# A change to a kernel

A Trainium2 kernel in raw Bass. Each change is traced through the code before it is run; then its result is given, and at the end why.

## The inputs

The reference program's inputs, by name, type and shape:

~~~text
x: float32 [32, 256, 256]
adj: float32 [256, 256]
L0_gnn_w3_w: float32 [256, 512]
L0_gnn_w3_b: float32 [256]
L0_gnn_u3_w: float32 [256, 256]
L0_gnn_u3_b: float32 [256]
L0_gnn_w4_w: float32 [256, 512]
L0_gnn_w4_b: float32 [256]
L0_gnn_w5_w: float32 [256, 512]
L0_gnn_w5_b: float32 [256]
L0_gnn_u5_w: float32 [256, 256]
L0_gnn_u5_b: float32 [256]
L1_gnn_Wq: float32 [256, 256]
L1_gnn_Wk: float32 [256, 256]
L1_gnn_Wv: float32 [256, 256]
L2_gnn_weight: float32 [256, 256]
L2_gnn_bias: float32 [256]
L3_gnn_weight: float32 [256, 256]
L3_gnn_bias: float32 [256]
~~~

## The kernel

This version passes the check below. Parts that the changes do not touch are left out, as marked.

~~~python
from contextlib import ExitStack
import concourse.bass as bass
from concourse import mybir
P = 128
F32 = mybir.dt.float32
F32R = mybir.dt.float32r
ALU = mybir.AluOpType
ACT = mybir.ActivationFunctionType
AX = mybir.AxisListType
EPS = 1e-5
TINY = 1.1754944e-38
class Split:
    def __init__(self, hi, lo):
        self.hi, self.lo = hi, lo
class State:
    def __init__(self, sb, sem, name, full, by_graph):
        self.feat = sb(f"{name}_feat", full)
        self.feat_hi, self.feat_lo = sb(f"{name}_feat_hi", full, F32R), sb(f"{name}_feat_lo", full, F32R)
        self.node_hi, self.node_lo = sb(f"{name}_node_hi", by_graph, F32R), sb(f"{name}_node_lo", by_graph, F32R)
        self.s_feat = sem(f"{name}_s_feat")
        self.s_feat_hi, self.s_feat_lo = sem(f"{name}_s_feat_hi"), sem(f"{name}_s_feat_lo")
        self.s_turned = sem(f"{name}_s_turned")
        self.s_blocks, self.s_moved = sem(f"{name}_s_blocks"), sem(f"{name}_s_moved")
        self.s_node_hi, self.s_node_lo = sem(f"{name}_s_node_hi"), sem(f"{name}_s_node_lo")
# ... lines 25 to 27 left out
        self.ps0, self.ps1 = psum(f"{name}_ps0", full), psum(f"{name}_ps1", full)
# ... lines 29 to 49 left out
class Layers:
    def __init__(self, sb, sem, name, lane, per_graph, input_t, s_input_t, pair_before, sum_split, normed, result, v,
                 rel_split, sq_sum):
        self.ps0, self.ps1 = lane.ps0, lane.ps1
# ... lines 54 to 56 left out
        self.sum_t = lane.cand
        self.sum_hi, self.sum_lo = sum_split
        self.normed = normed
        self.result = result
        self.x_hi, self.x_lo = per_graph(lane.a_hi), per_graph(lane.a_lo)
        self.y_hi, self.y_lo = per_graph(lane.rh_hi), per_graph(lane.rh_lo)
        self.v_hi, self.v_lo = v
        self.rel, self.rel_sq = per_graph(lane.gate), per_graph(lane.z)
        self.rel_hi, self.rel_lo = rel_split
        self.sq_sum = sq_sum
        G, N = sq_sum.shape[1:]
        C = N // P
        self.stats = sb(name + "_stats", [P, G, C, 6])
        self.moments = sb(name + "_moments", [P, G, C, 2])
        self.pad = sb(name + "_pad", [P, G])
        self.var_eps = sb(name + "_var_eps", [P, G, C])
        self.rstd = sb(name + "_rstd", [P, G, C])
        self.inv_var = sb(name + "_inv_var", [P, G, C])
        self.std = sb(name + "_std", [P, G, C])
        self.norm_sq = sb(name + "_norm_sq", [P, G, C])
        self.norm_inv = sb(name + "_norm_inv", [P, G, C])
        self.s_residual = sem(name + "_layer_residual")
        self.s_sum_t = sem(name + "_layer_sum_t")
        self.s_sum_hi = sem(name + "_layer_sum_hi")
        self.s_sum_lo = sem(name + "_layer_sum_lo")
        self.s_sum_turned = sem(name + "_layer_sum_turned")
        self.s_inv_var = sem(name + "_layer_inv_var")
        self.s_std = sem(name + "_layer_std")
        self.s_sum = sem(name + "_layer_sum")
        self.s_stats = sem(name + "_layer_stats")
        self.s_moments = sem(name + "_layer_moments")
        self.s_var = sem(name + "_layer_var")
        self.s_rstd = sem(name + "_layer_rstd")
        self.s_normed = sem(name + "_layer_normed")
# ... lines 91 to 93 left out
        self.s_v = sem(name + "_layer_v")
        self.s_v_hi = sem(name + "_layer_v_hi")
        self.s_v_lo = sem(name + "_layer_v_lo")
        self.s_rel = sem(name + "_layer_rel")
        self.s_masked = sem(name + "_layer_masked")
# ... lines 99 to 113 left out
def build(nc, x, adj, w3_w, w3_b, u3_w, u3_b, w4_w, w4_b, w5_w, w5_b, u5_w, u5_b, wq, wk, wv,
          l2_w, l2_b, l3_w, l3_b, out):
    B, N, D = x.shape
    C = N // P
    G = 2
    T = G * N
    PAIRS = B // G
    assert N == D and C == 2 and T == 512
    LAST = PAIRS - 1
# ... lines 123 to 126 left out
    with ExitStack() as ctx:
        def sb(name, shape, dt=F32):
            return ctx.enter_context(nc.sbuf_tensor(name, shape, dt))
        def sem(name):
            return ctx.enter_context(nc.semaphore(name))
        def split_matrix(name):
            return Split(sb(name + "_hi", [P, C, D], F32R), sb(name + "_lo", [P, C, D], F32R))
# ... lines 134 to 145 left out
        adj_nat = sb("adj_nat", [P, C, N])
# ... lines 147 to 161 left out
        def psum(name, shape):
            return ctx.enter_context(nc.psum_tensor(name, shape, F32))
# ... lines 164 to 166 left out
        back = Lane(sb, psum, sem, "b", state_b, [P, C, T])
        def per_graph(t):
            return t[:].rearrange("p c (k n) -> p c k n", k=C)
        def quarters(t):
            return t[:].rearrange("p c (u n) -> p (c u) n", u=2)
        state_f.blocks, state_f.moved = quarters(front.gate), quarters(front.z)
# ... lines 173 to 177 left out
        def nodes(name, dt=F32):
            return sb(name, [P, G, C, D], dt)
        main = Layers(sb, sem, "b", back, per_graph, input_t, s_input_t, 0,
                      (sb("sum_hi", [P, C, T], F32R), sb("sum_lo", [P, C, T], F32R)), nodes("normed"), nodes("result"),
                      (nodes("v_hi", F32R), nodes("v_lo", F32R)), (nodes("rel_hi", F32R), nodes("rel_lo", F32R)),
                      sb("sq_sum", [P, G, N]))
        last_pair = Layers(sb, sem, "f", front, per_graph, x_front[:].rearrange("p g c d -> p g (c d)"), s_input_t, LAST,
                           (state_b.feat_hi, state_b.feat_lo), per_graph(state_f.feat), per_graph(front.gate),
                           (per_graph(state_f.feat_hi), per_graph(state_f.feat_lo)), (state_f.node_hi, state_f.node_lo),
                           front.cand[:, 0, :].rearrange("p (g n) -> p g n", g=G))
        w3_nat, w4_nat, w5_nat = back.gate[:], back.z[:], back.kept[:]
        flat = lambda t: t[:].rearrange("p g c d -> p (g c) d")
        halves = lambda t: (t[:, 0].rearrange("p (c d) -> p c d", c=C), t[:, 1].rearrange("p (c d) -> p c d", c=C))
        u3_nat, u5_nat = halves(back.cand)
# ... lines 192 to 195 left out
        s_stored = sem("s_stored")
# ... lines 197 to 202 left out
        def upto(n, k=1):
            return 2 * n + k + 1
        def ln(q, j, g):
            return 8 * q + 2 * j + g + 1
        def conv(q, j, g=1):
            return 4 * q + 2 * j + g + 1
        prepared = [adjT, u3T, w4T, w34T, w5T, u5T, wvT, wqk, norm_adjT]
        def prep_bank(i):
            ps = (back.ps0, back.ps1)[i // 2 % 2]
            return ps[:, i % 2, :].rearrange("p (c n) -> p c n", c=C)
        def later(n):
            return not (isinstance(n, int) and n == 0)
        block = ctx.enter_context(nc.Block())
        @block.sync
        def _(sp):
            def rows(w):
                return w.rearrange("(c p) d -> p c d", p=P)
# ... lines 220 to 225 left out
            sp.dma_start(u5_nat, rows(u5_w)).then_inc(s_load["u5"], 16)
            sp.dma_start(wv_nat, rows(wv)).then_inc(s_load["v"], 16)
            sp.dma_start(wq_nat, rows(wq)).then_inc(s_load["qk"], 16)
            sp.dma_start(wk_nat, rows(wk)).then_inc(s_load["qk"], 16)
            sp.dma_start(w2_nat, rows(l2_w)).then_inc(s_load["l23"], 16)
            sp.dma_start(w3s_nat, rows(l3_w)).then_inc(s_load["l23"], 16)
            def load_front(p):
                if not later(p - 1):
                    sp.wait_ge(s_in_turned, upto(0))
                sp.wait_ge(state_f.s_node_lo, upto(2 * p - 2))
                sp.dma_start(x_front[:], x_pairs[p]).then_inc(s_x_front, 16)
            def load_blocks(p):
                if later(p - 1):
                    sp.wait_ge(state_f.s_feat, upto(2 * p - 2))
                for b in range(4):
                    sp.dma_start(x_blocks[32 * b:32 * b + 32].rearrange("k c (r i) -> k c r i", i=32),
                                 x_turnable[p, b]).then_inc(s_x_blocks, 16)
            def keep_input(p):
                sp.wait_ge(state_f.s_feat, upto(2 * p))
                if later(p):
                    sp.wait_ge(main.s_residual, upto(p - 1))
                sp.dma_start(input_t[:], state_f.feat[:]).then_inc(s_input_t, 16)
            def keep_last_input():
                sp.wait_ge(state_f.s_feat, upto(2 * LAST))
                sp.wait_ge(state_f.s_node_lo, upto(2 * LAST))
                sp.dma_start(last_pair.input_t, state_f.feat[:]).then_inc(s_input_t, 16)
            def move_blocks(S, turn):
                sp.wait_ge(S.s_blocks, 2 * turn)
                for a in range(4):
                    for b in range(4):
                        sp.dma_start(S.moved[32 * a:32 * a + 32, b],
                                     S.blocks[32 * b:32 * b + 32, a]).then_inc(S.s_moved, 16)
            def store(Y, q):
                sp.wait_ge(Y.s_normed, ln(q, 3, 1))
                sp.dma_start(out_pairs[q + Y.pair_before], Y.result[:]).then_inc(s_stored, 16)
            load_front(1)
            load_blocks(1)
            keep_input(0)
            with sp.Fori(1, LAST) as p:
                load_front(p + 1)
                load_blocks(p + 1)
                keep_input(p)
                move_blocks(state_f, p)
                store(main, p - 1)
            keep_last_input()
            store(main, LAST - 1)
            store(last_pair, 0)
            sp.wait_ge(s_stored, 16 * PAIRS)
        @block.gpsimd
        def _(pool):
            pool.memset(ident[:], 0.0).then_inc(s_consts, 1)
            pool.memset(ones[:], 1.0).then_inc(s_consts, 1)
            pool.memset(neg_half[:], -0.5).then_inc(s_consts, 1)
            pool.memset(eps[:], EPS).then_inc(s_consts, 1)
            pool.wait_ge(s_consts, 4)
            pool.affine_select(out=ident[:], in_=ident[:], compare_op=ALU.not_equal, fill=1.0, base=0,
                               pattern=[[-1, P]], channel_multiplier=1).then_inc(s_consts, 1)
            def inverse_std(Y, q, j, g):
                pool.wait_ge(Y.s_moments, ln(q, j, g))
                pool.tensor_tensor(Y.var_eps[:, g], Y.moments[:, g, :, 1], eps[:], ALU.add).then_inc(Y.s_var, 1)
                pool.wait_ge(Y.s_var, ln(q, j, g))
                pool.tensor_tensor(Y.rstd[:, g], Y.var_eps[:, g], neg_half[:], ALU.pow).then_inc(Y.s_rstd, 1)
                if j == 0:
                    pool.wait_ge(Y.s_rstd, ln(q, 0, g))
                    pool.tensor_tensor(Y.inv_var[:, g], Y.rstd[:, g], Y.rstd[:, g], ALU.mult).then_inc(Y.s_inv_var, 1)
                    pool.tensor_tensor(Y.std[:, g], Y.var_eps[:, g], Y.rstd[:, g], ALU.mult).then_inc(Y.s_std, 1)
            def inverse_norm(Y, q, g):
                pool.wait_ge(Y.s_norm_sq, upto(q, g))
                pool.tensor_tensor(Y.norm_inv[:, g], Y.norm_sq[:, g], neg_half[:], ALU.pow).then_inc(Y.s_norm_inv, 1)
            def body(q):
                for k in range(2):
                    inverse_std(main, q, 0, k)
                for k in range(2):
                    inverse_norm(main, q, k)
                for k in range(2):
                    inverse_std(main, q, 1, k)
                for k in range(2):
                    inverse_std(main, q, 2, k)
                for k in range(2):
                    inverse_std(main, q, 3, k)
# ... lines 306 to 336 left out
        def _(pe):
            def product(bank, stationary, moving, start=True, stop=True):
                terms = [(s, m) for (sh, sl), (mh, ml) in zip(stationary, moving)
                         for s, m in ((sh, mh), (sh, ml), (sl, mh))]
                for i, (s, m) in enumerate(terms):
                    last = pe.matmul(bank, s, m, start=start and i == 0, stop=stop and i == len(terms) - 1,
                                     skip_group_check=True)
                return last
            def columns(m, k):
                return [(m.hi[:, c, k * P:(k + 1) * P], m.lo[:, c, k * P:(k + 1) * P]) for c in range(C)]
            def whole(m):
                return [(m.hi[:, c, :], m.lo[:, c, :]) for c in range(C)]
            def graph_columns(hi, lo, g, k):
                return [(hi[:, g, c, k * P:(k + 1) * P], lo[:, g, c, k * P:(k + 1) * P]) for c in range(C)]
            def graph_whole(hi, lo, g):
                return [(hi[:, g, c, :], lo[:, g, c, :]) for c in range(C)]
            def turn_matrix(i, src):
                bank = prep_bank(i)
                for k in range(C):
                    for c in range(C):
                        last = pe.transpose(bank[:, k, c * P:(c + 1) * P], src[:, c, k * P:(k + 1) * P], ident[:])
                last.then_inc(s_prep, 1)
            def query_key_matrix():
                bank = prep_bank(7)
                for k in range(C):
                    for c in range(C):
                        last = pe.matmul(bank[:, k, :], wq_nat[:, c, k * P:(k + 1) * P], wk_nat[:, c, :],
                                         start=c == 0, stop=c == C - 1)
                last.then_inc(s_prep, 1)
            def turn_first(k):
                pe.wait_ge(s_x_front, 16)
                for g in range(G):
                    for c in range(C):
                        last = pe.transpose(front.ps0[:, k, g * N + c * P:g * N + (c + 1) * P],
                                            x_front[:, g, c, k * P:(k + 1) * P], ident[:])
                last.then_inc(s_in_turned, 1)
            def mix(L, n, k, pair=None):
                S = L.state
                pe.wait_ge(S.s_node_lo, upto(n))
                if L is back and later(n):
                    pe.wait_ge(main.s_ax_lo, conv(n - 1, 1, k))
                if pair is not None and later(pair):
                    pe.wait_ge(state_b.s_node_lo, upto(pair - 1, k))
                for g in range(G):
                    last = product(L.ps1[:, k, g * N:(g + 1) * N],
                                   graph_columns(S.node_hi, S.node_lo, g, k), whole(adjT))
                last.then_inc(L.s_mixed, 1)
            def base(L, n, k, pair=None):
                S = L.state
                if pair is not None:
                    pe.wait_ge(front.s_z, upto(n - 1, k))
                pe.wait_ge(S.s_feat_lo, upto(n))
                if L is back and later(n):
                    pe.wait_ge(main.s_normed, ln(n - 1, 3, k))
                product(L.ps0[:, k], columns(u3T, k),
                        [(S.feat_hi[:, c], S.feat_lo[:, c]) for c in range(C)], stop=False).then_inc(L.s_base, 1)
            def mixed(L):
                return [(L.a_hi[:, c], L.a_lo[:, c]) for c in range(C)]
            def reset(L, n, k):
                pe.wait_ge(L.s_a_lo, upto(n))
                product(L.ps0[:, k], columns(w4T, k), mixed(L), start=False).then_inc(L.s_reset, 1)
            def update(L, n, k):
                pe.wait_ge(L.s_r, upto(n, k))
                product(L.ps0[:, k], columns(w34T, k), mixed(L), start=False).then_inc(L.s_update, 1)
            def candidate_mixed(L, n, k):
                pe.wait_ge(L.s_a_lo, upto(n))
                product(L.ps1[:, k], columns(w5T, k), mixed(L), stop=False)
            def candidate_reset(L, n, k):
                pe.wait_ge(L.s_rh_lo, upto(n))
                product(L.ps1[:, k], columns(u5T, k), [(L.rh_hi[:, c], L.rh_lo[:, c]) for c in range(C)],
                        start=False).then_inc(L.s_cand, 1)
            def turn(ps1, g, feat, done):
                for c in range(C):
                    for k in range(C):
                        last = pe.transpose(ps1[:, g, c * D + k * P:c * D + (k + 1) * P],
                                            feat[:, k, g * N + c * P:g * N + (c + 1) * P], ident[:])
                last.then_inc(done, 1)
            def turn_h(S, v, g):
                pe.wait_ge(S.s_feat, upto(v))
                turn(front.ps1, g, S.feat, S.s_turned)
            def turn_sum(Y, q, g):
                pe.wait_ge(Y.s_sum_t, upto(q))
                turn(Y.ps1, g, Y.sum_t, Y.s_sum_turned)
            def sum_whole(Y, g):
                return [(Y.sum_hi[:, c, g * N:(g + 1) * N], Y.sum_lo[:, c, g * N:(g + 1) * N]) for c in range(C)]
            def sum_columns(Y, g, k):
                at = g * N + k * P
                return [(Y.sum_hi[:, c, at:at + P], Y.sum_lo[:, c, at:at + P]) for c in range(C)]
            def keys(Y, q, g):
                pe.wait_ge(Y.s_sum_lo, upto(q))
                for k in range(C):
                    last = product(Y.ps0[:, g, k * N:(k + 1) * N], columns(wqk, k), sum_whole(Y, g))
                last.then_inc(Y.s_y, 1)
            def values(Y, q, g):
                pe.wait_ge(Y.s_sum_lo, upto(q))
                pe.wait_ge(Y.s_normed, ln(q, 0, g))
                for c in range(C):
                    last = product(Y.ps1[:, g, c * D:(c + 1) * D], sum_columns(Y, g, c), whole(wvT))
                last.then_inc(Y.s_v, 1)
            def relate(Y, q, g):
                pe.wait_ge(Y.s_y_lo, upto(q, g))
                for c in range(C):
                    last = product(Y.ps0[:, g, c * N:(c + 1) * N], sum_columns(Y, g, c),
                                   graph_whole(Y.y_hi, Y.y_lo, g))
                last.then_inc(Y.s_rel, 1)
            def sum_squares(Y, q, g):
                pe.wait_ge(Y.s_v_lo, upto(q, g))
                pe.wait_ge(Y.s_sq_sum, upto(q, g))
                for c in range(C):
                    last = pe.matmul(Y.ps1[:, g, 2 * c:2 * c + 2], Y.sq_sum[:, g, c * P:(c + 1) * P], ones[:],
                                     start=True, stop=True, skip_group_check=True)
                last.then_inc(Y.s_norm, 1)
            def attend(Y, q, g):
                pe.wait_ge(Y.s_v_lo, upto(q, g))
                pe.wait_ge(Y.s_rel_lo, upto(q, g))
                for c in range(C):
                    last = product(Y.ps0[:, g, c * D:(c + 1) * D], graph_columns(Y.rel_hi, Y.rel_lo, g, c),
                                   graph_whole(Y.v_hi, Y.v_lo, g), start=c == 0)
                last.then_inc(Y.s_attended, 1)
            def mix_nodes(Y, q, j, g):
                pe.wait_ge(Y.s_x_lo, conv(q, j, g))
                if j == 0:
                    pe.wait_ge(Y.s_norm_sq, upto(q, g))
                for k in range(C):
                    last = product(Y.ps1[:, g, k * N:(k + 1) * N], graph_columns(Y.x_hi, Y.x_lo, g, k),
                                   whole((adjT, norm_adjT)[j]))
                last.then_inc(Y.s_ax, 1)
            def convolve(Y, q, j, g):
                pe.wait_ge(Y.s_filled, conv(q, j, g))
                pe.wait_ge(Y.s_ax_lo, conv(q, j, g))
                for c in range(C):
                    last = product(Y.ps0[:, g, c * D:(c + 1) * D], graph_columns(Y.y_hi, Y.y_lo, g, c),
                                   whole((w2s, w3s)[j]), start=False)
                last.then_inc(Y.s_conv, 1)
            def body(p, q):
# ... lines 472 to 485 left out
                for k in range(2):
                    base(front, 2 * p, k, p)
                reset(front, 2 * p, 0)
                turn_sum(main, q, 0)
                reset(front, 2 * p, 1)
                turn_sum(main, q, 1)
                update(front, 2 * p, 0)
                candidate_mixed(front, 2 * p, 0)
                keys(main, q, 0)
# ... lines 495 to 529 left out
            def finish():
# ... lines 531 to 586 left out
                keys(main, LAST - 1, 1)
                for k in range(2):
                    turn_sum(last_pair, 0, k)
                values(main, LAST - 1, 0)
                keys(last_pair, 0, 0)
                relate(main, LAST - 1, 1)
                sum_squares(main, LAST - 1, 0)
                relate(last_pair, 0, 0)
                attend(main, LAST - 1, 0)
                values(last_pair, 0, 0)
                keys(last_pair, 0, 1)
                values(last_pair, 0, 1)
                sum_squares(last_pair, 0, 0)
                values(main, LAST - 1, 1)
                attend(last_pair, 0, 0)
                sum_squares(main, LAST - 1, 1)
                relate(last_pair, 0, 1)
# ... lines 604 to 681 left out
        def _(act):
            def copy(dst, src):
                return act.activation(dst, src, ACT.Copy)
# ... lines 685 to 687 left out
            def prep_hi(i):
                act.wait_ge(s_prep, i + 1)
                copy(prepared[i].hi[:], prep_bank(i)).then_inc(s_prep_hi, 1)
            def input_nodes_hi(p, g):
                act.wait_ge(s_x_front, 16 * p + 16)
                if later(p):
                    act.wait_ge(front.s_mixed, upto(2 * p - 1))
                copy(state_f.node_hi[:, g], x_front[:, g]).then_inc(state_f.s_node_hi, 1)
            def first_hi(k):
                act.wait_ge(s_in_turned, upto(0, k))
                copy(state_f.feat_hi[:, k], front.ps0[:, k]).then_inc(state_f.s_feat_hi, 1)
                copy(state_f.feat[:, k], front.ps0[:, k]).then_inc(state_f.s_feat, 1)
            def input_hi(p, k):
                act.wait_ge(front.s_base, upto(2 * p - 1))
                feat_hi(state_f, 2 * p, k)
            def a_hi(L, n, k):
                act.wait_ge(L.s_mixed, upto(n, k))
                copy(L.a_hi[:, k], L.ps1[:, k]).then_inc(L.s_a_hi, 1)
            def reset_gate(L, n, k):
                act.wait_ge(L.s_reset, upto(n, k))
                act.activation(L.gate[:, k], L.ps0[:, k], ACT.Sigmoid, bias=bias_r[:, k:k + 1]).then_inc(L.s_r, 1)
            def rh_hi(L, n, k):
                act.wait_ge(L.s_rh, upto(n, k))
                copy(L.rh_hi[:, k], L.gate[:, k]).then_inc(L.s_rh_hi, 1)
            def update_gate(L, n, k):
                act.wait_ge(L.s_update, upto(n, k))
                act.activation(L.z[:, k], L.ps0[:, k], ACT.Sigmoid, bias=bias_z[:, k:k + 1]).then_inc(L.s_z, 1)
            def candidate(L, n, k):
                act.wait_ge(L.s_cand, upto(n, k))
                act.activation(L.cand[:, k], L.ps1[:, k], ACT.Tanh, bias=bias_c[:, k:k + 1]).then_inc(L.s_tanh, 1)
            def feat_hi(S, v, k):
                act.wait_ge(S.s_feat, upto(v, k))
                if S is state_b and later(v):
                    act.wait_ge(back.s_base, upto(v - 1))
                copy(S.feat_hi[:, k], S.feat[:, k]).then_inc(S.s_feat_hi, 1)
            def node_hi(S, v, g, turned):
                act.wait_ge(S.s_turned, turned)
                if S is state_b and later(v):
                    act.wait_ge(back.s_mixed, upto(v - 1))
                copy(S.node_hi[:, g].rearrange("p c d -> p (c d)"), front.ps1[:, g]).then_inc(S.s_node_hi, 1)
            def moved_hi(S, v, g, turn):
                act.wait_ge(S.s_moved, 256 * turn)
                if S is state_b and later(v):
                    act.wait_ge(back.s_mixed, upto(v - 1))
                rows = S.moved[:, :, g * P:(g + 1) * P].rearrange("p q (u i) -> p u q i", i=32)
                copy(S.node_hi[:, g].rearrange("p h (c q i) -> p (h c) q i", q=4, i=32), rows).then_inc(S.s_node_hi, 1)
            def graph_hi(dst, src, ready, count, g, done):
                act.wait_ge(ready, count)
                copy(dst[:, g].rearrange("p c n -> p (c n)"), src).then_inc(done, 1)
            def sum_hi(Y, q, k):
                act.wait_ge(Y.s_sum_t, upto(q, k))
                copy(Y.sum_hi[:, k], Y.sum_t[:, k]).then_inc(Y.s_sum_hi, 1)
            def keys_hi(Y, q, g):
                graph_hi(Y.y_hi, Y.ps0[:, g], Y.s_y, upto(q, g), g, Y.s_y_hi)
            def values_hi(Y, q, g):
                graph_hi(Y.v_hi, Y.ps1[:, g], Y.s_v, upto(q, g), g, Y.s_v_hi)
            def relation_hi(Y, q, g):
                act.wait_ge(Y.s_masked, upto(q, g))
                copy(Y.rel_hi[:, g], Y.rel[:, g]).then_inc(Y.s_rel_hi, 1)
            def relation_squares(Y, q, g):
                act.wait_ge(Y.s_masked, upto(q, g))
                act.wait_ge(Y.s_std, upto(q, g))
                for c in range(C):
                    last = act.activation(Y.rel_sq[:, g, c], Y.rel[:, g, c], ACT.Square, scale=Y.std[:, g, c:c + 1])
                last.then_inc(Y.s_rel_sq, 1)
            def conv_x_hi(Y, q, j, g):
                act.wait_ge(Y.s_normed, ln(q, j + 1, g))
                copy(Y.x_hi[:, g], Y.normed[:, g]).then_inc(Y.s_x_hi, 1)
            def conv_ax_hi(Y, q, j, g):
                graph_hi(Y.y_hi, Y.ps1[:, g], Y.s_ax, conv(q, j, g), g, Y.s_ax_hi)
# ... lines 758 to 955 left out
        def _(dve):
            def full(t):
                return t.bitcast(F32)
            def prep_lo(i, src):
                dve.wait_ge(s_prep_hi, i + 1)
                m = (prepared + [w2s, w3s])[i]
                dve.tensor_tensor(m.lo[:], src, full(m.hi[:]), ALU.subtract).then_inc(s_prep_lo, 1)
            def sum_halves(w, name):
                dve.wait_ge(s_load[name], 16)
                dve.tensor_tensor(w[:, :, 0:D], w[:, :, 0:D], w[:, :, D:2 * D], ALU.add).then_inc(s_halves, 1)
            def update_minus_reset():
                dve.wait_ge(s_halves, 2)
                dve.tensor_tensor(w3_nat[:, :, 0:D], w3_nat[:, :, 0:D], w4_nat[:, :, 0:D],
                                  ALU.subtract).then_inc(s_halves, 1)
# ... lines 970 to 982 left out
            def a_lo(L, n, k):
                dve.wait_ge(L.s_a_hi, upto(n, k))
                dve.tensor_tensor(L.a_lo[:, k], L.ps1[:, k], full(L.a_hi[:, k]), ALU.subtract).then_inc(L.s_a_lo, 1)
            def reset_h(L, n, k):
                dve.wait_ge(L.state.s_feat, upto(n, k))
                dve.wait_ge(L.s_r, upto(n, k))
                dve.tensor_tensor(L.gate[:, k], L.gate[:, k], L.state.feat[:, k], ALU.mult).then_inc(L.s_rh, 1)
            def rh_lo(L, n, k):
                dve.wait_ge(L.s_rh_hi, upto(n, k))
                dve.tensor_tensor(L.rh_lo[:, k], L.gate[:, k], full(L.rh_hi[:, k]), ALU.subtract).then_inc(L.s_rh_lo, 1)
            def keep(L, n, k):
                dve.wait_ge(L.state.s_feat, upto(n, k))
                dve.wait_ge(L.s_z, upto(n, k))
                dve.scalar_tensor_tensor(L.kept[:, k], L.z[:, k], 1.0, L.state.feat[:, k], ALU.subtract,
                                         ALU.mult).then_inc(L.s_kept, 1)
            def candidate_part(L, n, k):
                dve.wait_ge(L.s_tanh, upto(n, k))
                dve.tensor_tensor(L.cand[:, k], L.z[:, k], L.cand[:, k], ALU.mult).then_inc(L.s_zc, 1)
            def new_h(L, n, k, dst, done):
                dve.wait_ge(L.s_kept, upto(n, k))
                dve.wait_ge(L.s_zc, upto(n, k))
                dve.tensor_tensor(dst[:, k], L.cand[:, k], L.kept[:, k], ALU.subtract).then_inc(done, 1)
            def first_h(p, k):
                dve.wait_ge(s_input_t, 16 * p + 16)
                new_h(front, 2 * p, k, state_f.feat, state_f.s_feat)
            def residual(Y, L, q, n, k):
                dve.wait_ge(L.s_kept, upto(n, k))
                dve.wait_ge(Y.s_input_t, 16 * (q + Y.pair_before) + 16)
                dve.tensor_tensor(Y.kept[:, k], Y.kept[:, k], Y.input_t[:, k], ALU.subtract).then_inc(Y.s_residual, 1)
            def new_sum(Y, q, n, k):
                dve.wait_ge(Y.s_residual, upto(q, k))
                dve.wait_ge(Y.s_zc, upto(n, k))
                dve.tensor_tensor(Y.sum_t[:, k], Y.zc[:, k], Y.kept[:, k], ALU.subtract).then_inc(Y.s_sum_t, 1)
            def hand_over_h(p, k):
                if later(p):
                    dve.wait_ge(back.s_kept, upto(p - 1, k))
                new_h(front, 2 * p + 1, k, state_b.feat, state_b.s_feat)
            def feat_lo(S, v, k):
                dve.wait_ge(S.s_feat_hi, upto(v, k))
                dve.tensor_tensor(S.feat_lo[:, k], S.feat[:, k], full(S.feat_hi[:, k]),
                                  ALU.subtract).then_inc(S.s_feat_lo, 1)
            def node_lo(S, v, g):
                dve.wait_ge(S.s_node_hi, upto(v, g))
                dve.tensor_tensor(S.node_lo[:, g], front.ps1[:, g].rearrange("p (c d) -> p c d", c=C),
                                  full(S.node_hi[:, g]), ALU.subtract).then_inc(S.s_node_lo, 1)
            def turn_state(S, v, c):
                dve.wait_ge(S.s_feat, upto(v, c))
                out = S.blocks.rearrange("p q (u c i) -> p u q c i", c=C, i=32)[:, :, :, c]
                dve.transpose(out, S.feat[:, c].rearrange("p (u q i) -> p u q i", q=4, i=32)).then_inc(S.s_blocks, 1)
            def moved_lo(S, v, g):
                dve.wait_ge(S.s_node_hi, upto(v, g))
                rows = S.moved[:, :, g * P:(g + 1) * P].rearrange("p q (u i) -> p u q i", i=32)
                def cells(t):
                    return t[:, g].rearrange("p h (c q i) -> p (h c) q i", q=4, i=32)
                dve.tensor_tensor(cells(S.node_lo), rows, full(cells(S.node_hi)), ALU.subtract).then_inc(S.s_node_lo, 1)
            def input_nodes_lo(p, g):
                dve.wait_ge(state_f.s_node_hi, upto(2 * p, g))
                dve.tensor_tensor(state_f.node_lo[:, g], x_front[:, g], full(state_f.node_hi[:, g]),
                                  ALU.subtract).then_inc(state_f.s_node_lo, 1)
            def turn_blocks(p, k):
                dve.wait_ge(s_x_blocks, 64 * p)
                dve.transpose(state_f.feat[:, k], x_blocks[:, k]).then_inc(state_f.s_feat, 1)
            def input_lo(p, k):
                feat_lo(state_f, 2 * p, k)
            def layer_sum(Y, j, g, c):
                if j == 1:
                    return Y.normed[:, g, c]
                return (Y.ps1 if j == 0 else Y.ps0)[:, g, c * D:(c + 1) * D]
            def stats_of(Y, q, j, g):
                if j == 0:
                    dve.wait_ge(Y.s_sum_turned, upto(q, g))
                elif j == 1:
                    dve.wait_ge(Y.s_sum, upto(q, g))
                else:
                    dve.wait_ge(Y.s_conv, conv(q, j - 2, g))
                for c in range(C):
                    last = dve.bn_stats(Y.stats[:, g, c], layer_sum(Y, j, g, c))
                last.then_inc(Y.s_stats, 1)
            def moments_of(Y, q, j, g):
                dve.wait_ge(Y.s_stats, ln(q, j, g))
                dve.memset(Y.pad[:, g:g + 1], 0.0)
                for c in range(C):
                    last = dve.bn_aggr(Y.moments[:, g, c], Y.stats[:, g, c])
                last.then_inc(Y.s_moments, 1)
            def normalise(Y, q, j, g):
                dve.wait_ge(Y.s_rstd, ln(q, j, g))
                dst = Y.result if j == 3 else Y.normed
                if j == 3 and later(q):
                    dve.wait_ge(s_stored, 16 * q)
                for c in range(C):
                    last = dve.tensor_scalar(dst[:, g, c], layer_sum(Y, j, g, c), Y.moments[:, g, c, 0:1],
                                             Y.rstd[:, g, c:c + 1], ALU.subtract, ALU.mult)
                last.then_inc(Y.s_normed, 1)
            def graph_bank(ps, g):
                return ps[:, g].rearrange("p (c d) -> p c d", c=C)
            def sum_attended(Y, q, g):
                dve.wait_ge(Y.s_norm_inv, upto(q, g))
                dve.wait_ge(Y.s_attended, upto(q, g))
                for c in range(C):
                    last = dve.scalar_tensor_tensor(Y.normed[:, g, c], Y.ps0[:, g, c * D:(c + 1) * D],
                                                    Y.norm_inv[:, g, c:c + 1], Y.normed[:, g, c], ALU.mult, ALU.add)
                last.then_inc(Y.s_sum, 1)
            def fill(Y, q, j, g):
                dve.wait_ge(Y.s_normed, ln(q, j + 1, g))
                dve.tensor_tensor(graph_bank(Y.ps0, g), Y.normed[:, g], bias_out[:, j], ALU.add).then_inc(Y.s_filled, 1)
            def graph_lo(lo, hi, src, ready, count, g, done):
                dve.wait_ge(ready, count)
                dve.tensor_tensor(lo[:, g], src, full(hi[:, g]), ALU.subtract).then_inc(done, 1)
            def sum_lo(Y, q, k):
                dve.wait_ge(Y.s_sum_hi, upto(q, k))
                dve.tensor_tensor(Y.sum_lo[:, k], Y.sum_t[:, k], full(Y.sum_hi[:, k]), ALU.subtract).then_inc(Y.s_sum_lo, 1)
            def keys_lo(Y, q, g):
                graph_lo(Y.y_lo, Y.y_hi, graph_bank(Y.ps0, g), Y.s_y_hi, upto(q, g), g, Y.s_y_lo)
            def values_lo(Y, q, g):
                graph_lo(Y.v_lo, Y.v_hi, graph_bank(Y.ps1, g), Y.s_v_hi, upto(q, g), g, Y.s_v_lo)
            def mask(Y, q, g):
                dve.wait_ge(Y.s_rel, upto(q, g))
                dve.wait_ge(Y.s_inv_var, upto(q, g))
                for c in range(C):
                    last = dve.scalar_tensor_tensor(Y.rel[:, g, c], Y.ps0[:, g, c * N:(c + 1) * N],
                                                    Y.inv_var[:, g, c:c + 1], adj_nat[:, c], ALU.mult, ALU.mult)
                last.then_inc(Y.s_masked, 1)
            def relation_lo(Y, q, g):
                graph_lo(Y.rel_lo, Y.rel_hi, Y.rel[:, g], Y.s_rel_hi, upto(q, g), g, Y.s_rel_lo)
            def squares_sum(Y, q, g):
                dve.wait_ge(Y.s_rel_sq, upto(q, g))
                dve.tensor_tensor(Y.sq_sum[:, g], Y.rel_sq[:, g, 0], Y.rel_sq[:, g, 1], ALU.add).then_inc(Y.s_sq_sum, 1)
            def norms(Y, q, g):
                dve.wait_ge(Y.s_norm, upto(q, g))
                dve.tensor_copy(Y.norm_sq[:, g], Y.ps1[:, g, 0:2 * C:2]).then_inc(Y.s_norm_sq, 1)
            def conv_x_lo(Y, q, j, g):
                graph_lo(Y.x_lo, Y.x_hi, Y.normed[:, g], Y.s_x_hi, conv(q, j, g), g, Y.s_x_lo)
            def conv_ax_lo(Y, q, j, g):
                graph_lo(Y.y_lo, Y.y_hi, graph_bank(Y.ps1, g), Y.s_ax_hi, conv(q, j, g), g, Y.s_ax_lo)
            def body(p, q):
# ... lines 1118 to 1131 left out
                candidate_part(back, q, 0)
                input_lo(p, 1)
                new_sum(main, q, q, 0)
                for k in range(2):
                    a_lo(front, 2 * p, k)
                residual(main, back, q, q, 1)
                candidate_part(back, q, 1)
                new_sum(main, q, q, 1)
                reset_h(front, 2 * p, 0)
                sum_lo(main, q, 0)
                stats_of(main, q, 0, 0)
                sum_lo(main, q, 1)
# ... lines 1144 to 1223 left out
            def finish():
# ... lines 1225 to 1275 left out
                a_lo(front, 2 * LAST + 2, 0)
                new_sum(main, LAST - 1, LAST - 1, 1)
                a_lo(front, 2 * LAST + 2, 1)
                stats_of(main, LAST - 1, 0, 0)
                sum_lo(main, LAST - 1, 0)
                reset_h(front, 2 * LAST + 2, 0)
                sum_lo(main, LAST - 1, 1)
                moments_of(main, LAST - 1, 0, 0)
                stats_of(main, LAST - 1, 0, 1)
                reset_h(front, 2 * LAST + 2, 1)
                moments_of(main, LAST - 1, 0, 1)
                rh_lo(front, 2 * LAST + 2, 0)
                normalise(main, LAST - 1, 0, 0)
                rh_lo(front, 2 * LAST + 2, 1)
                normalise(main, LAST - 1, 0, 1)
                keep(front, 2 * LAST + 2, 0)
                residual(last_pair, front, 0, 2 * LAST + 2, 0)
                keep(front, 2 * LAST + 2, 1)
# ... lines 1294 to 1298 left out
                sum_lo(last_pair, 0, 0)
                new_sum(last_pair, 0, 2 * LAST + 2, 1)
                mask(main, LAST - 1, 0)
                stats_of(last_pair, 0, 0, 0)
                sum_lo(last_pair, 0, 1)
                keys_lo(main, LAST - 1, 1)
                stats_of(last_pair, 0, 0, 1)
                moments_of(last_pair, 0, 0, 0)
                squares_sum(main, LAST - 1, 0)
                values_lo(main, LAST - 1, 0)
                keys_lo(last_pair, 0, 0)
                relation_lo(main, LAST - 1, 0)
                norms(main, LAST - 1, 0)
                normalise(last_pair, 0, 0, 0)
                moments_of(last_pair, 0, 0, 1)
                mask(main, LAST - 1, 1)
                mask(last_pair, 0, 0)
                normalise(last_pair, 0, 0, 1)
                sum_attended(main, LAST - 1, 0)
                squares_sum(last_pair, 0, 0)
                stats_of(main, LAST - 1, 1, 0)
# ... lines 1320 to 1468 left out
_INS = ["x", "adj", "L0_gnn_w3_w", "L0_gnn_w3_b", "L0_gnn_u3_w", "L0_gnn_u3_b", "L0_gnn_w4_w", "L0_gnn_w4_b",
        "L0_gnn_w5_w", "L0_gnn_w5_b", "L0_gnn_u5_w", "L0_gnn_u5_b", "L1_gnn_Wq", "L1_gnn_Wk", "L1_gnn_Wv",
        "L2_gnn_weight", "L2_gnn_bias", "L3_gnn_weight", "L3_gnn_bias"]
def kernel(**inputs):
# ... lines 1473 to 1477 left out
    for name in _INS:
        a = _np.ascontiguousarray(inputs[name])
        arrays[f"in_{name}"] = a
        args.append(nc.dram_tensor(f"in_{name}", a.shape, mybir.dt.from_np(a.dtype), kind="ExternalInput").ap())
    shape = inputs["x"].shape
    args.append(nc.dram_tensor("out_0", shape, F32, kind="ExternalOutput").ap())
# ... lines 1484 to 1487 left out
~~~

## The check

Each version is built for the chip and then run in the instruction-level simulator with its race detector on. The run must end, and the outputs must be finite and agree with the reference within bounds. A version can fail by a data race, a semaphore race, a deadlock, NaN or inf, wrong values, a read of memory that it has not written, or a refusal by the build. The simulator fills memory that was never written with NaN and refuses most reads of bytes that still belong to an earlier tile. The race detector takes semaphore waits and drains, with what follows from them, as order. Queue order serves between TensorE's matmuls and transposes, except in the row-tile case below; on another engine it does not order a compute instruction's write after an earlier compute instruction's read, whatever the distance. It also counts as data races, when nothing orders them, two engines on one PSUM bank and 32-partition quadrant, reads included; two matmuls from different row tiles of one tiling mode into one bank and quadrant; and two Pool instructions in which different Q7 cores both read or both write the same 16 partitions, the cores being counted from each operand's start partition. A wait on an engine's compute instruction covers its earlier compute instructions. Most reads of SBUF or PSUM bytes last written under another tensor's name are refused, padding included.

## Change 1, to the kernel above

~~~diff
--- before.py
+++ after.py
@@ -72,7 +72,6 @@
         self.var_eps = sb(name + "_var_eps", [P, G, C])
         self.rstd = sb(name + "_rstd", [P, G, C])
         self.inv_var = sb(name + "_inv_var", [P, G, C])
-        self.std = sb(name + "_std", [P, G, C])
         self.norm_sq = sb(name + "_norm_sq", [P, G, C])
         self.norm_inv = sb(name + "_norm_inv", [P, G, C])
         self.s_residual = sem(name + "_layer_residual")
@@ -81,7 +80,7 @@
         self.s_sum_lo = sem(name + "_layer_sum_lo")
         self.s_sum_turned = sem(name + "_layer_sum_turned")
         self.s_inv_var = sem(name + "_layer_inv_var")
-        self.s_std = sem(name + "_layer_std")
+        self.s_sum_blocks, self.s_sum_moved = sem(name + "_layer_sum_blocks"), sem(name + "_layer_sum_moved")
         self.s_sum = sem(name + "_layer_sum")
         self.s_stats = sem(name + "_layer_stats")
         self.s_moments = sem(name + "_layer_moments")
@@ -185,6 +184,7 @@
                            (state_b.feat_hi, state_b.feat_lo), per_graph(state_f.feat), per_graph(front.gate),
                            (per_graph(state_f.feat_hi), per_graph(state_f.feat_lo)), (state_f.node_hi, state_f.node_lo),
                            front.cand[:, 0, :].rearrange("p (g n) -> p g n", g=G))
+        main.sum_blocks, main.sum_moved = quarters(back.z), main.result[:].rearrange("p g c d -> p (g c) d")
         w3_nat, w4_nat, w5_nat = back.gate[:], back.z[:], back.kept[:]
         flat = lambda t: t[:].rearrange("p g c d -> p (g c) d")
         halves = lambda t: (t[:, 0].rearrange("p (c d) -> p c d", c=C), t[:, 1].rearrange("p (c d) -> p c d", c=C))
@@ -255,6 +255,14 @@
                     for b in range(4):
                         sp.dma_start(S.moved[32 * a:32 * a + 32, b],
                                      S.blocks[32 * b:32 * b + 32, a]).then_inc(S.s_moved, 16)
+            def move_sum(Y, q):
+                sp.wait_ge(Y.s_sum_blocks, upto(q))
+                if later(q):
+                    sp.wait_ge(s_stored, 16 * q)
+                for a in range(4):
+                    for b in range(4):
+                        sp.dma_start(Y.sum_moved[32 * a:32 * a + 32, b],
+                                     Y.sum_blocks[32 * b:32 * b + 32, a]).then_inc(Y.s_sum_moved, 16)
             def store(Y, q):
                 sp.wait_ge(Y.s_normed, ln(q, 3, 1))
                 sp.dma_start(out_pairs[q + Y.pair_before], Y.result[:]).then_inc(s_stored, 16)
@@ -265,6 +273,7 @@
                 load_front(p + 1)
                 load_blocks(p + 1)
                 keep_input(p)
+                move_sum(main, p - 1)
                 move_blocks(state_f, p)
                 store(main, p - 1)
             keep_last_input()
@@ -288,7 +297,6 @@
                 if j == 0:
                     pool.wait_ge(Y.s_rstd, ln(q, 0, g))
                     pool.tensor_tensor(Y.inv_var[:, g], Y.rstd[:, g], Y.rstd[:, g], ALU.mult).then_inc(Y.s_inv_var, 1)
-                    pool.tensor_tensor(Y.std[:, g], Y.var_eps[:, g], Y.rstd[:, g], ALU.mult).then_inc(Y.s_std, 1)
             def inverse_norm(Y, q, g):
                 pool.wait_ge(Y.s_norm_sq, upto(q, g))
                 pool.tensor_tensor(Y.norm_inv[:, g], Y.norm_sq[:, g], neg_half[:], ALU.pow).then_inc(Y.s_norm_inv, 1)
@@ -427,9 +435,10 @@
                 for k in range(C):
                     last = product(Y.ps0[:, g, k * N:(k + 1) * N], columns(wqk, k), sum_whole(Y, g))
                 last.then_inc(Y.s_y, 1)
-            def values(Y, q, g):
+            def values(Y, q, g, turned=False):
                 pe.wait_ge(Y.s_sum_lo, upto(q))
-                pe.wait_ge(Y.s_normed, ln(q, 0, g))
+                if turned:
+                    pe.wait_ge(Y.s_normed, ln(q, 0, g))
                 for c in range(C):
                     last = product(Y.ps1[:, g, c * D:(c + 1) * D], sum_columns(Y, g, c), whole(wvT))
                 last.then_inc(Y.s_v, 1)
@@ -486,9 +495,7 @@
                 for k in range(2):
                     base(front, 2 * p, k, p)
                 reset(front, 2 * p, 0)
-                turn_sum(main, q, 0)
                 reset(front, 2 * p, 1)
-                turn_sum(main, q, 1)
                 update(front, 2 * p, 0)
                 candidate_mixed(front, 2 * p, 0)
                 keys(main, q, 0)
@@ -587,17 +594,17 @@
                 keys(main, LAST - 1, 1)
                 for k in range(2):
                     turn_sum(last_pair, 0, k)
-                values(main, LAST - 1, 0)
+                values(main, LAST - 1, 0, True)
                 keys(last_pair, 0, 0)
                 relate(main, LAST - 1, 1)
                 sum_squares(main, LAST - 1, 0)
                 relate(last_pair, 0, 0)
                 attend(main, LAST - 1, 0)
-                values(last_pair, 0, 0)
+                values(last_pair, 0, 0, True)
                 keys(last_pair, 0, 1)
-                values(last_pair, 0, 1)
+                values(last_pair, 0, 1, True)
                 sum_squares(last_pair, 0, 0)
-                values(main, LAST - 1, 1)
+                values(main, LAST - 1, 1, True)
                 attend(last_pair, 0, 0)
                 sum_squares(main, LAST - 1, 1)
                 relate(last_pair, 0, 1)
@@ -740,15 +747,20 @@
             def keys_hi(Y, q, g):
                 graph_hi(Y.y_hi, Y.ps0[:, g], Y.s_y, upto(q, g), g, Y.s_y_hi)
             def values_hi(Y, q, g):
-                graph_hi(Y.v_hi, Y.ps1[:, g], Y.s_v, upto(q, g), g, Y.s_v_hi)
+                act.wait_ge(Y.s_v, upto(q, g))
+                act.wait_ge(Y.s_inv_var, upto(q, g))
+                for c in range(C):
+                    last = act.activation(Y.v_hi[:, g, c], Y.ps1[:, g, c * D:(c + 1) * D], ACT.Copy,
+                                          scale=Y.inv_var[:, g, c:c + 1])
+                last.then_inc(Y.s_v_hi, 1)
             def relation_hi(Y, q, g):
                 act.wait_ge(Y.s_masked, upto(q, g))
                 copy(Y.rel_hi[:, g], Y.rel[:, g]).then_inc(Y.s_rel_hi, 1)
             def relation_squares(Y, q, g):
                 act.wait_ge(Y.s_masked, upto(q, g))
-                act.wait_ge(Y.s_std, upto(q, g))
+                act.wait_ge(Y.s_rstd, ln(q, 0, g))
                 for c in range(C):
-                    last = act.activation(Y.rel_sq[:, g, c], Y.rel[:, g, c], ACT.Square, scale=Y.std[:, g, c:c + 1])
+                    last = act.activation(Y.rel_sq[:, g, c], Y.rel[:, g, c], ACT.Square, scale=Y.rstd[:, g, c:c + 1])
                 last.then_inc(Y.s_rel_sq, 1)
             def conv_x_hi(Y, q, j, g):
                 act.wait_ge(Y.s_normed, ln(q, j + 1, g))
@@ -1044,19 +1056,29 @@
                 dve.transpose(state_f.feat[:, k], x_blocks[:, k]).then_inc(state_f.s_feat, 1)
             def input_lo(p, k):
                 feat_lo(state_f, 2 * p, k)
+            def turn_sum_blocks(Y, q, c):
+                dve.wait_ge(Y.s_sum_t, upto(q, c))
+                out = Y.sum_blocks.rearrange("p q (u c i) -> p u q c i", c=C, i=32)[:, :, :, c]
+                dve.transpose(out, Y.sum_t[:, c].rearrange("p (u q i) -> p u q i", q=4, i=32)).then_inc(Y.s_sum_blocks, 1)
+            def moved_rows(Y, g, c):
+                at = 64 * (C * g + c)
+                return Y.sum_moved[:, :, at:at + 64]
             def layer_sum(Y, j, g, c):
                 if j == 1:
                     return Y.normed[:, g, c]
                 return (Y.ps1 if j == 0 else Y.ps0)[:, g, c * D:(c + 1) * D]
-            def stats_of(Y, q, j, g):
-                if j == 0:
-                    dve.wait_ge(Y.s_sum_turned, upto(q, g))
+            def stats_of(Y, q, j, g, turned=False):
+                if j == 0 and turned:
+                    dve.wait_ge(Y.s_sum_turned, g + 1)
+                elif j == 0:
+                    dve.wait_ge(Y.s_sum_moved, 256 * q + 256)
                 elif j == 1:
                     dve.wait_ge(Y.s_sum, upto(q, g))
                 else:
                     dve.wait_ge(Y.s_conv, conv(q, j - 2, g))
                 for c in range(C):
-                    last = dve.bn_stats(Y.stats[:, g, c], layer_sum(Y, j, g, c))
+                    src = layer_sum(Y, j, g, c) if j or turned else moved_rows(Y, g, c)
+                    last = dve.bn_stats(Y.stats[:, g, c], src)
                 last.then_inc(Y.s_stats, 1)
             def moments_of(Y, q, j, g):
                 dve.wait_ge(Y.s_stats, ln(q, j, g))
@@ -1064,14 +1086,18 @@
                 for c in range(C):
                     last = dve.bn_aggr(Y.moments[:, g, c], Y.stats[:, g, c])
                 last.then_inc(Y.s_moments, 1)
-            def normalise(Y, q, j, g):
+            def normalise(Y, q, j, g, turned=False):
                 dve.wait_ge(Y.s_rstd, ln(q, j, g))
                 dst = Y.result if j == 3 else Y.normed
                 if j == 3 and later(q):
                     dve.wait_ge(s_stored, 16 * q)
                 for c in range(C):
-                    last = dve.tensor_scalar(dst[:, g, c], layer_sum(Y, j, g, c), Y.moments[:, g, c, 0:1],
-                                             Y.rstd[:, g, c:c + 1], ALU.subtract, ALU.mult)
+                    src, cells = layer_sum(Y, j, g, c), dst[:, g, c]
+                    if j == 0 and not turned:
+                        src = moved_rows(Y, g, c).rearrange("p b (h i) -> p h b i", i=32)
+                        cells = cells.rearrange("p (h b i) -> p h b i", b=4, i=32)
+                    last = dve.tensor_scalar(cells, src, Y.moments[:, g, c, 0:1], Y.rstd[:, g, c:c + 1],
+                                             ALU.subtract, ALU.mult)
                 last.then_inc(Y.s_normed, 1)
             def graph_bank(ps, g):
                 return ps[:, g].rearrange("p (c d) -> p c d", c=C)
@@ -1094,14 +1120,15 @@
             def keys_lo(Y, q, g):
                 graph_lo(Y.y_lo, Y.y_hi, graph_bank(Y.ps0, g), Y.s_y_hi, upto(q, g), g, Y.s_y_lo)
             def values_lo(Y, q, g):
-                graph_lo(Y.v_lo, Y.v_hi, graph_bank(Y.ps1, g), Y.s_v_hi, upto(q, g), g, Y.s_v_lo)
+                dve.wait_ge(Y.s_v_hi, upto(q, g))
+                for c in range(C):
+                    last = dve.scalar_tensor_tensor(Y.v_lo[:, g, c], Y.ps1[:, g, c * D:(c + 1) * D],
+                                                    Y.inv_var[:, g, c:c + 1], full(Y.v_hi[:, g, c]), ALU.mult,
+                                                    ALU.subtract)
+                last.then_inc(Y.s_v_lo, 1)
             def mask(Y, q, g):
                 dve.wait_ge(Y.s_rel, upto(q, g))
-                dve.wait_ge(Y.s_inv_var, upto(q, g))
-                for c in range(C):
-                    last = dve.scalar_tensor_tensor(Y.rel[:, g, c], Y.ps0[:, g, c * N:(c + 1) * N],
-                                                    Y.inv_var[:, g, c:c + 1], adj_nat[:, c], ALU.mult, ALU.mult)
-                last.then_inc(Y.s_masked, 1)
+                dve.tensor_tensor(Y.rel[:, g], graph_bank(Y.ps0, g), adj_nat[:], ALU.mult).then_inc(Y.s_masked, 1)
             def relation_lo(Y, q, g):
                 graph_lo(Y.rel_lo, Y.rel_hi, Y.rel[:, g], Y.s_rel_hi, upto(q, g), g, Y.s_rel_lo)
             def squares_sum(Y, q, g):
@@ -1132,11 +1159,13 @@
                 candidate_part(back, q, 0)
                 input_lo(p, 1)
                 new_sum(main, q, q, 0)
+                turn_sum_blocks(main, q, 0)
                 for k in range(2):
                     a_lo(front, 2 * p, k)
                 residual(main, back, q, q, 1)
                 candidate_part(back, q, 1)
                 new_sum(main, q, q, 1)
+                turn_sum_blocks(main, q, 1)
                 reset_h(front, 2 * p, 0)
                 sum_lo(main, q, 0)
                 stats_of(main, q, 0, 0)
@@ -1276,18 +1305,18 @@
                 a_lo(front, 2 * LAST + 2, 0)
                 new_sum(main, LAST - 1, LAST - 1, 1)
                 a_lo(front, 2 * LAST + 2, 1)
-                stats_of(main, LAST - 1, 0, 0)
+                stats_of(main, LAST - 1, 0, 0, True)
                 sum_lo(main, LAST - 1, 0)
                 reset_h(front, 2 * LAST + 2, 0)
                 sum_lo(main, LAST - 1, 1)
                 moments_of(main, LAST - 1, 0, 0)
-                stats_of(main, LAST - 1, 0, 1)
+                stats_of(main, LAST - 1, 0, 1, True)
                 reset_h(front, 2 * LAST + 2, 1)
                 moments_of(main, LAST - 1, 0, 1)
                 rh_lo(front, 2 * LAST + 2, 0)
-                normalise(main, LAST - 1, 0, 0)
+                normalise(main, LAST - 1, 0, 0, True)
                 rh_lo(front, 2 * LAST + 2, 1)
-                normalise(main, LAST - 1, 0, 1)
+                normalise(main, LAST - 1, 0, 1, True)
                 keep(front, 2 * LAST + 2, 0)
                 residual(last_pair, front, 0, 2 * LAST + 2, 0)
                 keep(front, 2 * LAST + 2, 1)
@@ -1299,21 +1328,21 @@
                 sum_lo(last_pair, 0, 0)
                 new_sum(last_pair, 0, 2 * LAST + 2, 1)
                 mask(main, LAST - 1, 0)
-                stats_of(last_pair, 0, 0, 0)
+                stats_of(last_pair, 0, 0, 0, True)
                 sum_lo(last_pair, 0, 1)
                 keys_lo(main, LAST - 1, 1)
-                stats_of(last_pair, 0, 0, 1)
+                stats_of(last_pair, 0, 0, 1, True)
                 moments_of(last_pair, 0, 0, 0)
                 squares_sum(main, LAST - 1, 0)
                 values_lo(main, LAST - 1, 0)
                 keys_lo(last_pair, 0, 0)
                 relation_lo(main, LAST - 1, 0)
                 norms(main, LAST - 1, 0)
-                normalise(last_pair, 0, 0, 0)
+                normalise(last_pair, 0, 0, 0, True)
                 moments_of(last_pair, 0, 0, 1)
                 mask(main, LAST - 1, 1)
                 mask(last_pair, 0, 0)
-                normalise(last_pair, 0, 0, 1)
+                normalise(last_pair, 0, 0, 1, True)
                 sum_attended(main, LAST - 1, 0)
                 squares_sum(last_pair, 0, 0)
                 stats_of(main, LAST - 1, 1, 0)
~~~

### Trace

1. The hunks, in order.
 - `Layers.__init__`: `std` and `s_std` go; `s_sum_blocks` and `s_sum_moved` come.
 - `build`: `main.sum_blocks = quarters(back.z)`, and `main.sum_moved` is `main.result` viewed as [P, 4, 256].
 - SP: `move_sum` with 16 DMAs, called before `move_blocks` in the loop.
 - Pool: the `std` product goes.
 - PE: `values` waits on `s_normed` only if `turned`; the loop body loses both `turn_sum` calls; `finish` passes True.
 - ACT: `values_hi` scales by `inv_var`; `relation_squares` scales by `rstd`.
 - DVE: `turn_sum_blocks` and `moved_rows` are new; `stats_of`, `normalise`, `values_lo` and `mask` are altered; two `turn_sum_blocks` calls enter `body`; `finish` passes True.

2. Names and space. `std` is 4 floats per partition per instance, so space shrinks slightly. The printed users of `std` and `s_std` (Pool product, `relation_squares`) are both changed. Semaphores grow by one per instance, two in all; their total cannot be formed from the printed lines.

3. Algebra. Before, rel carried `inv_var` and its square was scaled by `std`: rstd² · std = rstd. Now raw rel is scaled by `rstd`, giving the same squares. In `attend` the contraction runs over the partitions of `rel[:, g, c]` and `v[:, g, c]`, both the nodes of chunk c, so moving the `inv_var` row factor to v keeps the product. `values_lo` forms ps1 · inv_var − v_hi, consistent with `values_hi`; it follows `s_v_hi`, whose ACT producer waited on `s_inv_var`. The algebra holds.

4. Does the block layout give node rows? A transpose of 32×32 blocks puts feature 32b+i, node 128u+32a+r into partition 32b+r, quarter a, offset 64u+32c+i. The DMA sends partitions 32b.. of quarter a to partitions 32a.. of quarter b. So `moved_rows(g, c)`, with `at = 64 * (2g + c)`, holds node 32a+r of chunk u=2g+c and feature 128h+32b+i at [b, 32h+i]. `"p b (h i) -> p h b i"` matches `"p (h b i) -> p h b i"` with 2·4·32 = 256. The statistics do not depend on element order, though whether the builder takes a [P, 4, 64] input to `bn_stats` for a [P, 6] output is not settled by the printed lines; the Trainium skill does not say.

5. Counts on SP. q=0: `s_sum_blocks` ≥ upto(0)=2, then 16 DMAs add 256, and `stats_of` waits for 256·0+256. Trip q=1: 4 and 512. For the last loop trip q = LAST−2: 2·LAST−2 and 256·(LAST−1). `s_stored` ≥ 16·q is met by stores of earlier trips, so `result` is free before it is reused. `finish` does not use the new path for the last main pair: `s_sum_turned` then starts from 0, and `g + 1` is right for both instances. The counts agree.

6. Is `result` overwritten by `normalise` j=3 while j=0 still reads it? Between them `fill` waits `dve.wait_ge(Y.s_normed, ln(q, j + 1, g))`, a wait above the j=0 count, which closes that reuse.

7. `values` without the `s_normed` wait: in the loop ps1 no longer holds the turned sum. Its previous reader in this trip is the tanh of `candidate`, which precedes `s_zc`, `s_sum_t`, `s_sum_hi` and the awaited `s_sum_lo`. That closes PE against ACT on ps1.

8. Which bytes of `back.z` does `turn_sum_blocks(main, q, 0)` write? `quarters` is `"p c (u n) -> p (c u) n"` on [P, 2, 512]: quarters 0 and 1 are `z[:, 0]`, quarters 2 and 3 are `z[:, 1]`. The output view `"p q (u c i) -> p u q c i"` at c=0 keeps all four q. So it writes offsets 64u..64u+31 of every quarter, which includes half of `z[:, 1]`: floats 0–31, 64–95 and so on.

9. Who still needs `z[:, 1]`? DVE order in `body` is `candidate_part(back, q, 0)`, `input_lo`, `new_sum(…, 0)`, `turn_sum_blocks(main, q, 0)`, two `a_lo`, `residual(…, 1)`, `candidate_part(back, q, 1)`. The last is `dve.tensor_tensor(L.cand[:, k], L.z[:, k], L.cand[:, k], ALU.mult)` with k=1: it reads all of `z[:, 1]`, after half was overwritten with transposed sums. Could c=0 be confined to `z[:, 0]`? No, by step 8 `[:, :, :, c]` leaves q whole.

10. Is that overwrite at least ordered with the read? `candidate_part(…, 1)` waits only `s_tanh` ≥ 2q+2. `a_lo` waits `s_a_hi`, `residual` waits `s_kept` and `s_input_t`. None is an increment of the turn or of a later DVE instruction: `s_kept` for this trip comes from `keep`, and `s_tanh` comes from ACT after PE's `s_cand`, which needs back's `rh_lo`. Nothing printed makes that chain depend on the turn; ACT's order in `body` is left out. DVE has no wait on `s_sum_blocks` either; only SP waits on it. The Trainium skill's VectorE page says the DRAIN between operations does not make a same-engine read after write safe without a semaphore. So write and read of the same `z[:, 1]` bytes are unordered.

11. The earlier read of `z[:, 1]` by `keep`: `turn_sum_blocks` waits on `s_sum_t` of `new_sum(…, 0)`, which covers earlier DVE instructions, `keep` among them if it is issued before; its place is left out. The second turn writes `z` after `new_sum(…, 1)` waited on `s_zc`, so that one is ordered after both candidate reads.

12. Later writes to z: `rel_sq` shares it, and ACT writes it after `mask`. `mask` is after `stats_of` in the DVE queue, which waited for all 256 of `s_sum_moved`, so the DMA reads are over.

13. Weighing. The overlap on `z[:, 1]` occurs in the first call of `body`, on every schedule. Its values would be wrong too, but the detector meets the unordered write and read during the run, before outputs are compared. The shape question on `bn_stats` stays open and weaker. Forecast: a data race on `back.z` between `turn_sum_blocks(main, q, 0)` and `candidate_part(back, q, 1)`; wrong values would follow if an unseen wait ordered the two.

Verdict before the run: it fails with a data race (chance of passing: 4 in 100).

### Result

The version failed with a data race.

~~~text
RaceCondition: Single-core race (core 0)
READ(b_z) without proper synchronization with prior op WRITE(b_z) which is DVE instruction #90, but this READ is only synchronized with DVE instructions through #89.
Prior Instruction I-3495 : DVE StreamTranspose wait:S[b_layer_sum_t]>=1 out=[dt.float32@b_z_set:[[1024, 128], [64, 4], [256, 4], [1, 32]]] in=[dt.float32@b_cand_set:[[1024, 128], [1, 512]]]  update:S[b_layer_sum_blocks]++1
Current Instruction I-3504 : DVE TensorTensor wait:S[b_s_tanh]>=2 out=[dt.float32@b_cand_set+512:[[1024, 128], [1, 512]]] in=[dt.float32@b_z_set+512:[[1024, 128], [1, 512]], dt.float32@b_cand_set+512:[[1024, 128], [1, 512]]] op=AluOpType.mult  update:S[b_s_zc]++1
~~~

## Trying a fix

Steps 8 to 10 found this: I-3495 is `turn_sum_blocks(main, q, 0)`, DVE #90; I-3504, reading `b_z_set+512`, is `candidate_part(back, q, 1)`, ordered only through #89. The read must finish first; a wait alone would leave wrong values. Turning after `new_sum(main, q, q, 1)` uses its `s_zc` wait.

~~~diff
--- before.py
+++ after.py
@@ -1160,5 +1160,4 @@
                 input_lo(p, 1)
                 new_sum(main, q, q, 0)
-                turn_sum_blocks(main, q, 0)
                 for k in range(2):
                     a_lo(front, 2 * p, k)
@@ -1166,4 +1165,5 @@
                 candidate_part(back, q, 1)
                 new_sum(main, q, q, 1)
+                turn_sum_blocks(main, q, 0)
                 turn_sum_blocks(main, q, 1)
                 reset_h(front, 2 * p, 0)
~~~

The wait of `new_sum(main, q, q, 1)` for `s_zc` at 2q+2 finishes both candidate reads before either turn overwrites `back.z`. The turns write disjoint offsets, and both still precede `stats_of`, so SP's counts of 2q+2 and 256 per trip stand. No space is added. The main remaining risk is the [P, 4, 64] input of `bn_stats`, which the race hid; then an ordering in left-out lines. A pass is more likely than not. Chance of passing: 72 in 100.

The patched version passed the check.

The run confirms that both turns, placed after `new_sum(main, q, q, 1)`, are ordered behind the candidate reads, and that `bn_stats` takes the [P, 4, 64] view; the patched version was not run on a chip. It cures the fault: half of `z[:, 1]` is no longer overwritten before its last use. What it gives up is the first turn's place ahead of the second half's `candidate_part`; the rest of the change stays.

## Why change 1 failed

The deciding rule is the check's: waits and drains give order, not DVE queue order. Before the change, no printed line in `body` wrote `back.z` between the two `candidate_part` calls, so the second read needed no protection from the first half's work.

A chip would be harmed too (not run): the overwrite comes first in the DVE queue, so half of the live `z[:, 1]` is lost before its last use.

The trace in hindsight. Steps 8 to 10 decided it. Step 11 left the place of `keep` open; printed lines settle it for k=1, since `residual(main, back, q, q, 1)` waits on `s_kept` with only two `a_lo` between it and the turn. Step 12 relied on the place of `mask` in `body`, which is left out, but its conclusion holds by printed lines: `relation_squares` waits on `s_rstd`, which follows `s_moments`, `s_stats` and so the wait of `stats_of` on `s_sum_moved`. Step 10 relied on the unseen ACT order; the message confirms the missing order. The doubt in step 4 on `bn_stats` is settled: the build had already taken the view when change 1 ran, so the race hid only its values, and the patched version keeps `moved_rows` and passes.

To carry over. When an intermediate is placed in a buffer that is still processed part by part, expand the write's access pattern into offsets for each call, and check that every part it reaches has already had its last read, ordered by a wait or a drain, or by what follows from them.
